# A change to a kernel

A Trainium2 kernel in raw Bass. Each change is traced through the code before it is run; then its result is given, and at the end why.

## The inputs

From the reference program:

~~~python
kernel_name = 'mk_decoder_postln_d1_seqx_r8_f45a67'
~~~

The reference program's inputs, by name, type and shape:

~~~text
x: float32 [64, 64, 128]
ctx_1024: float32 [64, 64, 128]
L0_attn_w_qc: float32 [128, 32]
L0_attn_w_qup: float32 [32, 512]
L0_attn_w_k: float32 [128, 64]
L0_attn_w_v: float32 [128, 64]
L0_attn_g_qnorm: float32 [64]
L0_attn_g_knorm: float32 [64]
L0_attn_w_gate: float32 [64, 3]
L0_attn_b_gate: float32 [3]
L0_attn_sink_logit: float32 [8]
L0_attn_w_out_group: float32 [2, 256, 64]
L0_attn_w_out: float32 [128, 128]
L0_xattn_Wq: float32 [128, 128]
L0_xattn_bq: float32 [128]
L0_xattn_Wk: float32 [128, 128]
L0_xattn_bk: float32 [128]
L0_xattn_Wv: float32 [128, 128]
L0_xattn_bv: float32 [128]
L0_xattn_Wo: float32 [128, 128]
L0_xattn_bo: float32 [128]
L0_ffn_norm_scale: float32 [128]
L0_ffn_gate_w: float32 [128, 8]
L0_ffn_gate_b: float32 [8]
L0_ffn_mlp1_w: float32 [8, 128, 512]
L0_ffn_mlp1_b: float32 [8, 512]
L0_ffn_mlp2_w: float32 [8, 256, 128]
L0_ffn_mlp2_b: float32 [8, 128]
~~~

## The kernel

This version passes the check below. Parts that the changes do not touch are left out, as marked.

~~~python
import numpy as np
import concourse.bass as bass
from concourse import mybir
from concourse.alu_op_type import AluOpType as ALU
from contextlib import ExitStack
F32 = mybir.dt.float32
BF16 = mybir.dt.bfloat16
F32R = mybir.dt.float32r
U32 = mybir.dt.uint32
HIGH = 0xFFFFF000
ACT = mybir.ActivationFunctionType
AX = mybir.AxisListType
P = 128
T = 64
NEG = -1.0e30
class Count:
    def __init__(self, eng, sem):
        self.eng, self.sem, self.n, self.shift = eng, sem, 0, None
    def add(self, ins):
        self.n += 1
        ins.then_inc(self.sem, 1)
        return self.n
    def upto(self, n):
        self.eng.wait_ge(self.sem, n if self.shift is None else self.shift + n)
    def settle(self):
        self.upto(self.n)
class Tile:
    def __init__(self, at, lag):
        i, u, unroll, tiles = at
        self.i, self.c, self.unroll = i, u - lag, unroll
        self.static = isinstance(i, int)
        self.t = i * unroll + self.c
        self.live = not self.static or 0 <= self.t < tiles
        self.u2, self.u4 = self.c % 2, self.c % 4
    def wait(self, eng, sem, per=1):
        eng.wait_ge(sem, (self.t + 1) * per)
    def free(self, eng, sem, ahead, per=1):
        if not self.static or self.t >= ahead:
# ... lines 39 to 41 left out
    def wait_ring(self, eng, sems, per, back=0):
        if not self.static or self.t >= back:
            n = len(sems)
            eng.wait_ge(self.ring(sems, back), (self.i * (self.unroll // n) + (self.c - back) // n + 1) * per)
def carry(eng, passed):
    eng.sem_inc(passed, 1)
def pipeline(eng, slot, tiles, lags, unroll, counts=()):
    first = -(-(lags + 2) // unroll)
    for s in range(first * unroll):
        before = [c.n for c in counts]
        slot((s // unroll, s % unroll, unroll, tiles))
    per = [unroll * (c.n - b) for c, b in zip(counts, before)]
    rounds = tiles // unroll
    assert tiles % unroll == 0 and rounds > first
    start = [c.n for c in counts]
    with eng.Fori(first, rounds) as i:
        for c, p in zip(counts, per):
            c.shift = (i - first) * p
        for u in range(unroll):
            slot((i, u, unroll, tiles))
    for c, p, b in zip(counts, per, start):
        assert c.n - b == p, (c.n - b, p)
        c.n, c.shift = b + p * (rounds - first), None
# ... lines 65 to 71 stand in the diff
    with ExitStack() as ctx:
        def sb(name, shape, dt=F32):
            return ctx.enter_context(nc.sbuf_tensor("a_" + name, shape, dt))
        def sem(name):
            return ctx.enter_context(nc.semaphore("a_" + name))
        wqcT = sb("wqcT", [32, P])
        wqup = sb("wqup", [32, H * D])
        wqkv = sb("wqkv", [P, H * D + 2 * D])
        wogT = sb("wogT", [D, 2, 256])
        wout = sb("wout", [D, 2, P])
# ... lines 82 to 94 left out
        idf = sb("idf", [P, P])
# ... lines 96 to 109 left out
        VB = sb("VB", [P, 4, 2, P])
# ... lines 111 to 132 left out
        E = sb("E", [P, 4, H, D])
# ... lines 134 to 142 left out
        ps = ctx.enter_context(nc.psum_tensor("a_ps", [P, 8, 512], F32))
# ... lines 144 to 151 left out
        loaded = sem("loaded")
        made = sem("made")
# ... lines 154 to 167 left out
        NLOAD = 18
        block = ctx.enter_context(nc.Block())
        @block.sync
        def _(sp):
            loads = [
                (wqcT[:, :], w_qcT), (wqup[:, :], w_qup),
                (wqkv[:, H * D:H * D + D], w_k), (wqkv[:, H * D + D:], w_v),
                (wogT[:, :, :], w_ogT.rearrange("g i f -> i g f")),
                (wout[:, :, :], w_out.rearrange("(g i) n -> i g n", g=2)),
                (gq[:, :], g_q.partition_broadcast(P)), (gk[:, :], g_k.partition_broadcast(P)),
                (gqc[0:D, :], g_q.rearrange("(d a) -> d a", a=1)), (gqc[D:P, :], g_q.rearrange("(d a) -> d a", a=1)),
                (wgate[0:D, :], w_gate), (wgate[D:P, :], w_gate),
                (bg[:, :], b_gate.partition_broadcast(P)), (snk[:, :], sink.partition_broadcast(P)),
                (cos[:, :], rope_cos), (sin[:, :], rope_sin), (maskf[:, :], mask), (idf[:, :], ident),
            ]
            assert len(loads) == NLOAD
            for dst, src in loads:
# ... lines 185 to 190 stand in the diff
                    sp.dma_start(xTt[:, a.u2, :], xT[:, bass.ds(a.t * P, P)]).then_inc(a.ring(xT_in), 16)
                b = Tile(at, 1)
                if b.live:
                    b.wait(sp, v_copied)
                    carry(sp, sp_passed)
                    sp.dma_start(v_dram[bass.ds(b.t * P, P), :], vs[:, b.u2, :]).then_inc(b.ring(v_kept), 16)
                e = Tile(at, 5)
                if e.live:
                    e.wait_ring(sp, v_kept, 16)
                    carry(sp, sp_passed)
                    e.free(sp, summed, 4)
                    carry(sp, sp_passed)
                    for q in range(2):
                        for h in range(2):
                            sp.dma_start(VB[D * h:D * h + D, e.u4, q, D * h:D * h + D],
                                         v_dram[bass.ds(e.t * P + D * q, D), :]).then_inc(e.ring(v_spread), 16)
# ... lines 207 to 212 left out
                if g.live:
                    g.wait(sp, x1_done)
                    carry(sp, sp_passed)
                    sp.dma_start(x1[bass.ds(g.t * P, P), :], xo[:, g.u2, :]).then_inc(g.ring(stored), 16)
            pipeline(sp, slot, tiles, LAG + 1, U)
            for k in stored:
                sp.wait_ge(k, 16 * tiles // 2)
        @block.tensor
        def _(pe):
            pe.wait_ge(loaded, 16 * NLOAD)
# ... lines 223 to 229 left out
            pe.wait_ge(made, 1)
            def slot(at):
# ... lines 232 to 247 left out
                if h.live:
                    h.wait(pe, mixed)
                    h.free(pe, PT_copied, 1)
                    for c in range(4):
                        last = nc.tensor.transpose(
                            ps_PT[:, c * P:(c + 1) * P],
                            Pm[:, h.u2, 2 * c:2 * c + 2, :].rearrange("p h d -> p (h d)"), idf[:, :])
                    last.then_inc(P_turned, 1)
                if d.live:
# ... lines 257 to 260 left out
                    for c in range(4):
                        nc.tensor.transpose(ps_qT[:, c * P:(c + 1) * P],
                                            qk[:, d.u4, 2 * c:2 * c + 2, :].rearrange("p h d -> p (h d)"), idf[:, :])
                    nc.tensor.transpose(ps_kT, kd[:, d.u2, :, :].rearrange("p h d -> p (h d)"),
                                        idf[:, :]).then_inc(turned, 1)
# ... lines 266 to 282 left out
                if h.live:
# ... lines 284 to 286 left out
                    for q in range(2):
                        last = nc.tensor.matmul(
                            ps_mT.rearrange("p (c t) -> p c t", c=4)[:, :, D * q:D * q + D],
                            VB[:, h.u4, q, :], PT[:, :, D * q:D * q + D], start=True, stop=True)
                    last.then_inc(summed, 1)
            pipeline(pe, slot, tiles, LAG, U)
        @block.scalar
        def _(act):
# ... lines 295 to 298 left out
            act.sem_inc(weights, 1)
            def slot(at):
# ... lines 301 to 316 left out
                if e.live:
                    e.wait(act, maxed)
                    e.free(act, mixed, 4)
                    for g in range(H):
                        last = nc.scalar.activation(E[:, e.u4, g, :], ps_Sh[:, g // 4, g % 4, 0:D], ACT.Exp,
# ... lines 322 to 335 left out
                if h.live:
                    h.wait(act, summed)
                    h.free(act, y_done, 1)
                    nc.scalar.activation(mT[:, :, :].rearrange("p c t -> p (c t)"), ps_mT,
                                         ACT.Copy).then_inc(mT_copied, 1)
            pipeline(act, slot, tiles, LAG, U)
        @block.gpsimd
        def _(pool):
            n = Count(pool, pool_n)
# ... lines 345 to 350 stand in the diff
            def slot(at):
                b, e, f, k = (Tile(at, n) for n in (1, 4, 6, 8))
                if b.live:
                    b.wait(pool, kq_copied)
                    b.free(pool, roped, 1)
                    q = qk[:, b.u4, :, :]
                    G.tensor_tensor(tb[:, :, 0:16], q[:, :, 16:32],
                                    sin[:, 0:16].unsqueeze(1).to_broadcast([P, 9, 16]), ALU.mult)
                    G.tensor_tensor(tb[:, :, 16:32], q[:, :, 0:16],
                                    sin[:, 16:32].unsqueeze(1).to_broadcast([P, 9, 16]),
                                    ALU.mult).then_inc(sined, 1)
                if e.live:
                    e.wait(pool, scores_kept)
                    e.free(pool, small_exp, 2)
                    c = n.add(G.tensor_tensor(gl[:, :, :], s5[:, e.u2, :, 2:5],
                                              rinv[:, e.u4, 0:H].unsqueeze(2).to_broadcast([P, H, 3]), ALU.mult))
                    n.upto(c)
                    G.tensor_tensor(arg[:, e.u2, :, 4:7], nbg[:, :].unsqueeze(1).to_broadcast([P, H, 3]),
                                    gl[:, :, :], ALU.subtract).then_inc(gate_args, 1)
                if f.live:
                    f.wait(pool, mixing)
                    f.free(pool, P_turned, 2)
                    c = n.add(G.tensor_tensor(
                        Pm[:, f.u2, :, :], E[:, f.u4, :, :],
# ... lines 375 to 377 left out
                    G.tensor_tensor(
                        Pv, Pv, pc[:, f.u2, :, :].rearrange("p h n -> p (h n)").unsqueeze(2)
                        .to_broadcast([P, 2 * H, 32]), ALU.add).then_inc(mixed, 1)
                if k.live:
                    k.wait(pool, ln_var)
                    G.tensor_tensor(rs[:, k.u2, :], ve[:, k.u2, :], halfneg[:, 0:1], ALU.pow).then_inc(ln_rstd, 1)
                if b.live:
                    b.wait(pool, mean_sq)
                    b.free(pool, exped, 4)
                    G.tensor_tensor(rinv[:, b.u4, :], ms[:, b.u2, :], halfneg[:, 0:9], ALU.pow).then_inc(inv_rms, 1)
                    b.wait(pool, inv_rms)
                    G.tensor_tensor(sc8[:, b.u4, :], rinv[:, b.u4, 0:H], root[:, :], ALU.mult).then_inc(scales, 1)
            pipeline(pool, slot, tiles, LAG, U, [n])
        @block.vector
        def _(dve):
            n = Count(dve, dve_n)
            V = nc.vector
            n.add(V.memset(VB[:, :, :, :], 0.0))
            n.add(V.memset(KB[:, :, :, :, :], 0.0))
            dve.wait_ge(loaded, 16 * NLOAD)
            n.add(V.tensor_copy(idb[:, :], idf[:, :]))
# ... lines 399 to 402 left out
            n.settle()
# ... lines 404 to 407 left out
            n.settle()
            dve.sem_inc(made, 1)
            def slot(at):
                b, c, d, e, f, k, l = (Tile(at, m) for m in (1, 2, 3, 4, 5, 8, 9))
                if l.live:
                    l.wait(dve, ln_rstd)
                    l.wait_ring(dve, stored, 16, back=2)
                    V.tensor_scalar(xo[:, l.u2, :], r[:, l.u2, :], mv[:, l.u2, 0:1], rs[:, l.u2, 0:1],
                                    ALU.subtract, ALU.mult).then_inc(x1_done, 1)
# ... lines 417 to 458 left out
                if e.live:
                    n.upto(n_mc)
                    n.add(V.tensor_tensor(arg[:, e.u2, :, 0:2], un[:, :, :],
                                          mc[:, :].unsqueeze(2).to_broadcast([P, H, 2]), ALU.subtract))
                    n_arg = n.add(V.tensor_tensor(arg[:, e.u2, :, 2], snk[:, :], mc[:, :], ALU.subtract))
# ... lines 464 to 467 left out
                if e.live:
                    n.upto(n_arg)
                    dve.sem_inc(args, 1)
# ... lines 471 to 510 left out
                    n.add(V.tensor_tensor(a1[:, :], a1[:, :], a2[:, :], ALU.add))
                    n.upto(n_gs)
                    n_rg = n.add(V.reciprocal(rg[:, :], gs[:, :]))
                if f.live:
                    n.upto(n_rg)
                    f.free(dve, mixed, 2)
                    n.add(V.tensor_tensor(pa[:, f.u2, :], a1[:, :], rg[:, :], ALU.mult))
                    n.add(V.tensor_tensor(a3[:, :], a3[:, :], rg[:, :], ALU.mult))
                    n.settle()
                    V.scalar_tensor_tensor(pc[:, f.u2, :, :], ex[:, f.u2, :, 0:2], 1.0 / 32,
# ... lines 521 to 527 stand in the diff
        def sb(name, shape, dt=F32):
# ... lines 529 to 549 stand in the diff
        PT = sb("PT", [P, 8, P])
        rz = sb("rz", [P, H])
        o = sb("o", [P, 2, P])
        oT = sb("oT", [P, 2, P])
        xb = sb("xb", [P, 2, P])
        xr = sb("xr", [P, 2, P])
        r = sb("r", [P, 2, P])
        st = sb("st", [P, 6])
        mv = sb("mv", [P, 2, 2])
        ve = sb("ve", [P, 2, 1])
        rs = sb("rs", [P, 2, 1])
        xo = sb("xo", [P, 2, P])
        ps = ctx.enter_context(nc.psum_tensor("x_ps", [P, 8, 512], F32))
        ps_x, ps_y = ps[:, 0, 0:P], ps[:, 0, P:2 * P]
        ps_q, ps_k, ps_oT = ps[:, 1, 0:P], ps[:, 1, P:2 * P], ps[:, 1, 2 * P:3 * P]
        ps_v = ps[:, 2, 0:2 * P].rearrange("p (b f) -> p b f", b=2)
# ... lines 566 to 573 stand in the diff
            sem(n) for n in ("x_turned", "x1T_ready", "projected", "q_ready", "k_ready", "v_ready"))
        k_spread, scored, shifted, exped = sem("k_spread"), sem("scored"), sem("shifted"), sem("exped")
        P_turned, PT_ready, summed, normed = sem("P_turned"), sem("PT_ready"), sem("summed"), sem("normed")
        o_turned, oT_ready, y_done, residual, y_added = (
            sem(n) for n in ("o_turned", "oT_ready", "y_done", "residual", "y_added"))
# ... lines 579 to 595 stand in the diff
                    a.free(sp, x_turned, 2)
                    carry(sp, sp_passed)
                    sp.dma_start(xa[:, a.u2, :], x1[bass.ds(a.t * P, P), :]).then_inc(a.ring(xa_in), 16)
                    a.free(sp, projected, 4)
                    carry(sp, sp_passed)
                    sp.dma_start(ct[:, a.u4, :], ctxT[:, bass.ds(a.t * P, P)]).then_inc(a.ring(ct_in), 16)
                if h.live:
                    h.free(sp, residual, 2)
                    carry(sp, sp_passed)
                    sp.dma_start(xb[:, h.u2, :], x1[bass.ds(h.t * P, P), :]).then_inc(h.ring(xb_in), 16)
                if l.live:
                    l.wait(sp, x2_done)
                    carry(sp, sp_passed)
                    sp.dma_start(x2[bass.ds(l.t * P, P), :], xo[:, l.u2, :]).then_inc(l.ring(stored), 16)
            pipeline(sp, slot, tiles, LAG + 1, U)
            for k in stored:
# ... lines 612 to 621 stand in the diff
                a, b, d, f, h, k = (Tile(at, n) for n in (0, 1, 3, 5, 7, 8))
                if h.live:
                    h.wait(pe, normed)
                    h.free(pe, oT_ready, 1)
                    before = Tile(at, 2)
                    if before.live:
                        before.wait(pe, q_ready)
                        before.wait(pe, k_ready)
                    nc.tensor.transpose(ps_oT, o[:, h.u2, :], idf[:, :]).then_inc(o_turned, 1)
                if k.live:
# ... lines 632 to 636 left out
                    nc.tensor.matmul(ps_y, oT[:, k.u2, :], wo[:, :], start=True, stop=True).then_inc(y_done, 1)
                if d.live:
# ... lines 639 to 641 left out
                    for g in range(4):
                        for q in range(2):
                            last = nc.tensor.matmul(
                                ps_S[T * q:T * q + T, 4 * g:4 * g + 4, :].rearrange("p h k -> p (h k)"),
                                qz[:, d.u4, g, T * q:T * q + T],
                                KB[:, d.u2, q, :, :].rearrange("p h k -> p (h k)"), start=True, stop=True)
                    last.then_inc(scored, 1)
                if f.live:
                    f.wait(pe, exped)
                    f.free(pe, PT_ready, 1)
                    for c in range(8):
                        last = nc.tensor.transpose(ps_PT[:, c, :],
                                                   E[:, f.u2, 2 * c:2 * c + 2, :].rearrange("p h k -> p (h k)"),
                                                   idf[:, :])
                    last.then_inc(P_turned, 1)
                if a.live:
# ... lines 658 to 661 left out
                    nc.tensor.transpose(ps_x, xa[:, a.u2, :], idf[:, :]).then_inc(x_turned, 1)
                if b.live:
# ... lines 664 to 670 left out
                    nc.tensor.matmul(ps_q, wq[:, :], x1T[:, b.u2, :], start=True, stop=True)
                    nc.tensor.matmul(ps_k, wk[:, :], ct[:, b.u4, :], start=True, stop=True)
                    for q in range(2):
                        for g in range(2):
                            last = nc.tensor.matmul(ps_v[T * g:T * g + T, q, :], ct[:, b.u4, T * q:T * q + T],
                                                    wv[:, :], start=True, stop=True)
                    last.then_inc(projected, 1)
                if f.live:
# ... lines 679 to 681 left out
                    for c in range(8):
                        for q in range(2):
                            last = nc.tensor.matmul(ps_O[T * q:T * q + T, c, :], PT[:, c, T * q:T * q + T],
                                                    VB[:, f.u4, q, c, :], start=True, stop=True)
                    last.then_inc(summed, 1)
            pipeline(pe, slot, tiles, LAG, U)
        @block.scalar
        def _(act):
            def slot(at):
# ... lines 691 to 695 left out
                if e.live:
                    e.wait(act, shifted)
                    e.free(act, P_turned, 2)
                    nc.scalar.activation(E[:, e.u2, :, :], sh[:, e.u2, :, :], ACT.Exp,
# ... lines 700 to 708 left out
                if b.live:
                    b.wait(act, projected)
                    b.free(act, scored, 4)
                    for g in range(4):
                        s = slice(32 * g, 32 * g + 32)
                        last = nc.scalar.activation(qz[s, b.u4, g, :], ps_q[s, :], ACT.Identity, bias=bqc[s, :])
                    last.then_inc(q_ready, 1)
                    b.free(act, k_spread, 2)
                    nc.scalar.activation(kT[:, b.u2, :], ps_k, ACT.Identity, bias=bkc[:, :]).then_inc(k_ready, 1)
                    b.free(act, summed, 4)
                    for g in range(2):
                        s = slice(T * g, T * g + T)
                        last = nc.scalar.activation(
                            VB[s, b.u4, :, :, D * g:D * g + D],
# ... lines 723 to 735 stand in the diff
                    k.wait(pool, ln_var)
                    nc.gpsimd.tensor_tensor(rs[:, k.u2, :], ve[:, k.u2, :], halfneg[:, :],
                                            ALU.pow).then_inc(ln_rstd, 1)
                if h.live:
                    h.wait_ring(pool, xb_in, 16)
                    h.free(pool, y_added, 2)
                    nc.gpsimd.tensor_tensor(xr[:, h.u2, :], xb[:, h.u2, :], bob[:, :], ALU.add).then_inc(residual, 1)
            pipeline(pool, slot, tiles, LAG, U)
        @block.vector
# ... lines 745 to 763 stand in the diff
                    l.wait(dve, ln_rstd)
                    l.wait_ring(dve, stored, 16, back=2)
                    V.tensor_scalar(xo[:, l.u2, :], r[:, l.u2, :], mv[:, l.u2, 0:1], rs[:, l.u2, 0:1],
                                    ALU.subtract, ALU.mult).then_inc(x2_done, 1)
                if g.live:
                    g.wait(dve, summed)
                    n_rz = n.add(V.reciprocal(rz[:, :].rearrange("p (c h) -> p c h", h=2), ps_O[:, :, 16:18]))
                if k.live:
                    k.wait(dve, y_done)
                    k.wait(dve, residual)
# ... lines 774 to 787 left out
                if d.live:
                    n.upto(n_mx)
                    d.free(dve, exped, 2)
                    V.tensor_tensor(sh[:, d.u2, :, :], ps_S, mx[:, :].unsqueeze(2).to_broadcast([P, H, T]),
                                    ALU.subtract).then_inc(shifted, 1)
                if k.live:
                    n.upto(n_st)
                    carry(dve, dve_passed)
                    n_mv = n.add(V.bn_aggr(mv[:, k.u2, :], st[:, :]))
                if c.live:
                    c.wait(dve, k_ready)
                    c.free(dve, scored, 2)
                    V.tensor_tensor(KB[:, c.u2, :, :, :],
                                    kT[:, c.u2, :].rearrange("p (b k) -> p b k", b=2).unsqueeze(2).to_broadcast([P, 2, 4, T]),
                                    hm[:, :].unsqueeze(1).unsqueeze(3).to_broadcast([P, 2, 4, T]),
                                    ALU.mult).then_inc(k_spread, 1)
                if k.live:
# ... lines 805 to 811 stand in the diff
    units = tiles // K
    with ExitStack() as ctx:
        def sb(name, shape, dt=F32):
# ... lines 815 to 835 stand in the diff
        ss = sb("ss", [P, 2, K])
        ms = sb("ms", [P, K])
        rr = sb("rr", [P, 2, K])
        t = sb("t", [P, K, P])
        tT = sb("tT", [P, 2, N])
        tTc = sb("tTc", [P, N])
        tTh = sb("tTh", [P, 2, N], F32R)
        tTl = sb("tTl", [P, 2, N], F32R)
        lg = sb("lg", [P, K, E])
        m1, m2, r1, r2, df = (sb(n_, [P, K]) for n_ in ("m1", "m2", "r1", "r2", "df"))
        eq, oh1, oh2, l2 = (sb(n_, [P, K, E]) for n_ in ("eq", "oh1", "oh2", "l2"))
        p1 = sb("p1", [P, K])
        p2 = sb("p2", [P, K])
        we = sb("we", [P, 2, K, E])
        wT = sb("wT", [E, K, P])
# ... lines 851 to 855 left out
        h = sb("h", [P, E, 2, N])
        st = sb("st", [P, K, 6])
        mv = sb("mv", [P, 2, K, 2])
        ve = sb("ve", [P, 2, K])
        rs = sb("rs", [P, 2, K])
        xo = sb("xo", [P, 2, K, P])
        ps = ctx.enter_context(nc.psum_tensor("m_ps", [P, 8, 512], F32))
        ps_g = ps[:, 0:2, :].rearrange("p a (j n) -> p a j n", j=2)
        ps_l = ps[:, 2:4, :].rearrange("p a (j n) -> p a j n", j=2)
        ps_y = ps[:, 4:6, 0:N].rearrange("p a (k n) -> p a k n", k=K)
        ps_t = ps[:, 6, 0:N]
# ... lines 867 to 873 stand in the diff
        logits, logit_gap, shares, routed, w_turned, wT_ready, biased, acc_ready = (
            sem(k) for k in ("logits", "logit_gap", "shares", "routed", "w_turned", "wT_ready", "biased", "acc_ready"))
        up, glu_ready, lin_ready, clipped, gated, prod_ready, act_ready, down, added = (
            sem(k) for k in ("up", "glu_ready", "lin_ready", "clipped", "gated", "prod_ready", "act_ready", "down", "added"))
# ... lines 878 to 887 stand in the diff
        def product(dst, w_high, w_low, t_high, t_low):
            nc.tensor.matmul(dst, w_high, t_high, start=True, stop=False)
            nc.tensor.matmul(dst, w_high, t_low, start=False, stop=False)
            return nc.tensor.matmul(dst, w_low, t_high, start=False, stop=True)
# ... lines 892 to 899 stand in the diff
                    a.free(sp, acc_ready, 2)
                    carry(sp, sp_passed)
                    sp.dma_start(x[:, a.u2, :, :], x2[bass.ds(a.t * N, N), :].rearrange("(k p) d -> p k d", p=P))\
                        .then_inc(a.ring(x_in), 16)
                if d.live:
                    d.wait(sp, out_done)
                    carry(sp, sp_passed)
                    sp.dma_start(out[bass.ds(d.t * N, N), :].rearrange("(k p) d -> p k d", p=P), xo[:, d.u2, :, :])\
                        .then_inc(d.ring(stored), 16)
            pipeline(sp, slot, units, LAG + 1, U)
            for k in stored:
# ... lines 911 to 918 stand in the diff
                    if b.live:
                        if e == 0:
                            b.wait(pe, tT_split, 2)
                        step(pe, b, glu_ready, e, 2)
                        step(pe, b, lin_ready, e, 2)
                        for half, ps_up in ((0, ps_g), (1, ps_l)):
                            for j in range(2):
                                last = product(ps_up[:, e % 2, j, :], W1h[:, e, half, j * P:(j + 1) * P],
                                               W1l[:, e, half, j * P:(j + 1) * P], tTh[:, b.u2, :], tTl[:, b.u2, :])
                        last.then_inc(up, 1)
                    if a.live and e == 3:
# ... lines 930 to 932 left out
                        for k in range(K):
                            last = nc.tensor.transpose(ps_t[:, k * P:(k + 1) * P], t[:, k, :], idf[:, :])
                        last.then_inc(t_turned, 1)
                    if a.live and e == 5:
                        a.wait(pe, tT_ready)
                        a.free(pe, acc_ready, 1)
                        for k in range(K):
                            last = nc.tensor.matmul(ps_lg[:, k, :], tT[:, a.u2, k * P:(k + 1) * P], gw[:, :],
                                                    start=True, stop=True)
                        last.then_inc(logits, 1)
                    if b.live and e == 1:
                        b.wait(pe, routed)
                        for k in range(K):
                            last = nc.tensor.transpose(ps_wT[:, k, :], we[:, b.u2, k, :], idf[:, :])
                        last.then_inc(w_turned, 1)
                    if b.live and e == 3:
                        b.wait(pe, wT_ready)
                        for k in range(K):
                            last = nc.tensor.matmul(ps_b[:, k, :], wT[:, k, :], B2[:, :], start=True, stop=True)
                        last.then_inc(biased, 1)
                    o, oe = (b, e - 4) if e >= 4 else (c, e + 4)
                    if o.live:
                        step(pe, o, act_ready, oe)
                        step(pe, o, added, oe, 2)
                        for k in range(K):
                            for j in range(2):
                                last = nc.tensor.matmul(ps_y[:, oe % 2, k, :], h[:, oe, j, k * P:(k + 1) * P],
                                                        W2[:, oe, j, :], start=(j == 0), stop=(j == 1))
# ... lines 961 to 963 left out
        def _(act):
            act.wait_ge(made, 3)
            def slot(at):
                a, b = Tile(at, 0), Tile(at, 1)
                for e in range(E):
# ... lines 969 to 986 left out
                    if a.live and e == 4:
                        a.wait(act, t_turned)
                        a.free(act, tT_split, 2, 2)
                        a.free(act, logits, 2)
                        nc.scalar.activation(tT[:, a.u2, :], ps_t, ACT.Copy, scale=ns[:, :]).then_inc(tT_ready, 1)
# ... lines 992 to 1003 left out
        def _(pool):
            nc.gpsimd.memset(halfneg[:, :], -0.5).then_inc(pool_n, 1)
            pool.wait_ge(pool_n, 1)
            def slot(at):
                a, b, d = (Tile(at, n_) for n_ in (0, 1, 2))
                for e in range(E):
# ... lines 1010 to 1017 left out
                                                ALU.pow).then_inc(ln_rstd, 1)
                    o, oe = (b, e - 1) if e >= 1 else (d, 7)
                    if o.live:
                        step(pool, o, gated, oe)
                        step(pool, o, down, oe, E)
                        step(pool, o, prod_ready, oe)
                        nc.gpsimd.tensor_tensor(h[:, oe, :, :], pr[:, oe % 4, :, :], sg[:, oe % 4, :, :],
                                                ALU.mult).then_inc(act_ready, 1)
            pipeline(pool, slot, units, LAG, U)
        @block.vector
# ... lines 1028 to 1042 stand in the diff
                def route(e, step_):
                    bc = lambda v: v.unsqueeze(2).to_broadcast([P, K, E])
                    rb = rt[:, :].unsqueeze(1).to_broadcast([P, K, E])
                    at_ = (e, step_)
                    if at_ == (0, 0):
                        a.wait(dve, squared)
                        a.free(dve, inv_rms, 1)
                        V.tensor_scalar(ms[:, :], ss[:, a.u2, :], 1.0 / P, 1e-5, ALU.mult, ALU.add).then_inc(mean_sq, 1)
                    if at_ == (2, 0):
                        a.wait(dve, inv_rms)
# ... lines 1053 to 1056 left out
                    if at_ == (5, 0):
                        a.wait(dve, logits)
                        n.add(V.tensor_tensor(lg[:, :, :], ps_lg, gb[:, :].unsqueeze(1).to_broadcast([P, K, E]),
                                              ALU.add))
                    if at_ == (5, 1):
                        n.settle()
                        n.add(V.tensor_reduce(m1[:, :], lg[:, :, :], AX.X, ALU.max))
                    if at_ == (5, 2):
                        n.settle()
                        for k in range(K):
                            n.add(V.scalar_tensor_tensor(eq[:, k, :], lg[:, k, :], m1[:, k:k + 1], rt[:, :],
                                                         ALU.is_equal, ALU.mult))
                    if at_ == (6, 0):
                        n.settle()
                        n.add(V.tensor_reduce(r1[:, :], eq[:, :, :], AX.X, ALU.max))
                    if at_ == (6, 1):
                        n.settle()
                        n.add(V.tensor_tensor(oh1[:, :, :], rb, bc(r1[:, :]), ALU.is_equal))
                        n.settle()
                        n.add(V.scalar_tensor_tensor(l2[:, :, :], oh1[:, :, :], -3.0e38, lg[:, :, :], ALU.mult, ALU.add))
                    if at_ == (6, 2):
                        n.settle()
                        n.add(V.tensor_reduce(m2[:, :], l2[:, :, :], AX.X, ALU.max))
                    if at_ == (7, 0):
                        n.settle()
                        V.tensor_tensor(df[:, :], m1[:, :], m2[:, :], ALU.subtract).then_inc(logit_gap, 1)
                        for k in range(K):
                            n.add(V.scalar_tensor_tensor(eq[:, k, :], l2[:, k, :], m2[:, k:k + 1], rt[:, :],
                                                         ALU.is_equal, ALU.mult))
                    if at_ == (7, 1):
                        n.settle()
                        n.add(V.tensor_reduce(r2[:, :], eq[:, :, :], AX.X, ALU.max))
                    if at_ == (7, 2):
                        n.settle()
                        a.wait(dve, shares, 2)
                        for k in range(K):
                            n.add(V.tensor_scalar(oh1[:, k, :], rt[:, :], r1[:, k:k + 1], p1[:, k:k + 1],
                                                  ALU.is_equal, ALU.mult))
                            n.add(V.tensor_scalar(oh2[:, k, :], rt[:, :], r2[:, k:k + 1], p2[:, k:k + 1],
                                                  ALU.is_equal, ALU.mult))
                        n.settle()
                        V.tensor_tensor(we[:, a.u2, :, :], oh1[:, :, :], oh2[:, :, :], ALU.add).then_inc(routed, 1)
                for e in range(E):
# ... lines 1100 to 1116 left out
                    o, oe = (b, e - 1) if e >= 1 else (c, E - 1)
                    if o.live:
# ... lines 1119 to 1121 left out
                        V.scalar_tensor_tensor(pr[:, oe % 4, :, :], xg[:, oe % 4, :, :], 7.0, xl[:, oe % 4, :, :],
                                               ALU.subtract, ALU.mult).then_inc(prod_ready, 1)
# ... lines 1124 to 1134 left out
                    if a.live and e == 5:
                        a.wait(dve, tT_ready)
                        a.free(dve, tT_split, 1, 2)
                        n.add(V.tensor_scalar(tTc[:, :].bitcast(U32), tT[:, a.u2, :].bitcast(U32), HIGH, None,
                                              ALU.bitwise_and))
                    if a.live and e == 6:
                        n.settle()
                        a.free(dve, up, 2, E)
                        V.tensor_copy(tTh[:, a.u2, :], tTc[:, :]).then_inc(tT_split, 1)
                        V.tensor_tensor(tTl[:, a.u2, :], tT[:, a.u2, :], tTc[:, :],
                                        ALU.subtract).then_inc(tT_split, 1)
                    if a.live:
                        route(e, 2)
                    if c.live and e == 4:
                        step(dve, c, added, E - 1)
                        for k in range(K):
                            n.add(V.bn_stats(st[:, k, :], acc[:, c.u2, k, :]))
                    if c.live and e == 5:
                        n.settle()
# ... lines 1154 to 1156 left out
                    if c.live and e == 6:
                        n.settle()
                        V.tensor_scalar(ve[:, c.u2, :], mv[:, c.u2, :, 1], 1e-5, None, ALU.add).then_inc(ln_var, 1)
                    if c.live and e == 7:
                        c.wait(dve, ln_rstd)
                        c.wait_ring(dve, stored, 16, back=2)
                        for k in range(K):
                            last = V.tensor_scalar(xo[:, c.u2, k, :], acc[:, c.u2, k, :], mv[:, c.u2, k, 0:1],
                                                   rs[:, c.u2, k:k + 1], ALU.subtract, ALU.mult)
                        last.then_inc(out_done, 1)
            pipeline(dve, slot, units, LAG, U, [n])
def build(nc, ap, out):
    rows = ap["x"].shape[0]
    tiles = rows // P
# ... lines 1171 to 1183 stand in the diff
    ang = np.arange(T, dtype=np.float32)[:, None] * inv[None, :]
    c, s = np.cos(ang).astype(np.float32), np.sin(ang).astype(np.float32)
    return np.tile(np.concatenate([c, c], 1), (2, 1)), np.tile(np.concatenate([-s, s], 1), (2, 1))
def mask_table():
    q = np.arange(P)[:, None] % T
    k = np.arange(T)[None, :]
    keys = np.where(k <= q, 0.0, NEG)
    blocks = np.where((np.arange(2)[None, :] + 1) * 32 - 1 <= q, 0.0, NEG)
    one = np.concatenate([keys, blocks, np.zeros((P, 3))], 1)
    return np.tile(one, (1, 4)).astype(np.float32)
def head_mask_table():
    return (np.arange(P)[:, None] // 8 % 4 == np.arange(4)[None, :]).astype(np.float32)
def rank_table():
    return np.broadcast_to(8.0 - np.arange(8), (P, 8)).astype(np.float32)
_OUT = (64, 64, 128)
def kernel(**inputs):
# ... lines 1200 to 1204 left out
    arrays = {
        "x": x, "xT": x.T, "ctxT": g["ctx_1024"].reshape(-1, P).T,
        "w_qcT": g["L0_attn_w_qc"].T, "w_ogT": g["L0_attn_w_out_group"].transpose(0, 2, 1),
        "w1": g["L0_ffn_mlp1_w"].reshape(8, P, 256, 2).transpose(1, 0, 3, 2),
        "b1": g["L0_ffn_mlp1_b"].reshape(8, 2, P, 2).transpose(2, 0, 3, 1),
        "w2": g["L0_ffn_mlp2_w"].reshape(8, 2, P, P).transpose(2, 0, 1, 3),
        "rope_cos": cos, "rope_sin": sin, "mask": mask_table(), "head_mask": head_mask_table(),
        "rank_table": rank_table(), "ident": np.eye(P, dtype=np.float32),
    }
    for new, old in (("w_qup", "attn_w_qup"), ("w_k", "attn_w_k"), ("w_v", "attn_w_v"), ("g_q", "attn_g_qnorm"),
                     ("g_k", "attn_g_knorm"), ("w_gate", "attn_w_gate"), ("b_gate", "attn_b_gate"),
                     ("sink", "attn_sink_logit"), ("w_out", "attn_w_out"), ("Wq", "xattn_Wq"), ("bq", "xattn_bq"),
                     ("Wk", "xattn_Wk"), ("bk", "xattn_bk"), ("Wv", "xattn_Wv"), ("bv", "xattn_bv"),
                     ("Wo", "xattn_Wo"), ("bo", "xattn_bo"), ("norm_scale", "ffn_norm_scale"),
                     ("gate_w", "ffn_gate_w"), ("gate_b", "ffn_gate_b"), ("b2", "ffn_mlp2_b")):
# ... lines 1220 to 1222 left out
    ap = {k: nc.dram_tensor(f"in_{k}", v.shape, mybir.dt.from_np(v.dtype), kind="ExternalInput").ap()
          for k, v in arrays.items()}
    out = nc.dram_tensor("out_x", (x.shape[0], P), F32, kind="ExternalOutput").ap()
# ... lines 1226 to 1228 left out
~~~

## The check

Each version is built for the chip and then run in the instruction-level simulator with its race detector on. The run must end, and the outputs must be finite and agree with the reference within bounds. A version can fail by a data race, a semaphore race, a deadlock, NaN or inf, wrong values, a read of memory that it has not written, or a refusal by the build. The simulator fills memory that was never written with NaN and refuses most reads of bytes that still belong to an earlier tile.

## Change 1, to the kernel above

~~~diff
--- before.py
+++ after.py
@@ -65,7 +65,7 @@
     for s in range(tiles, tiles + lags):
         slot((s // unroll, s % unroll, unroll, tiles))
 def attention(nc, x, xT, w_qcT, w_qup, w_k, w_v, g_q, g_k, w_gate, b_gate, sink, w_ogT, w_out,
-              rope_cos, rope_sin, mask, ident, v_dram, x1, tiles):
+              rope_cos, rope_sin, mask, ident, v_dram, x1, tiles, later):
     H, D, W = 8, 64, 69
     GW = 4 * W
     LAG, U = 9, 4
@@ -185,6 +185,9 @@
                 sp.dma_start(dst, src).then_inc(loaded, 16)
             def slot(at):
                 a = Tile(at, 0)
+                if a.static and a.live:
+                    for dst, src in later.loads[2 * a.t:2 * a.t + 2]:
+                        sp.dma_start(dst, src).then_inc(later.loaded, 16)
                 if a.live:
                     a.free(sp, projected, 2)
                     carry(sp, sp_passed)
@@ -345,6 +348,13 @@
             G = nc.gpsimd
             n.add(G.memset(halfneg[:, :], -0.5))
             n.add(G.memset(root[:, :], D ** -0.5))
+            G.memset(later.qz[:, :, :, :], 0.0).then_inc(later.cleared, 1)
+            G.memset(later.VB[:, :, :, :, :], 0.0).then_inc(later.cleared, 1)
+            G.memset(later.ones[:, :], 1.0).then_inc(later.cleared, 1)
+            pool.wait_ge(later.cleared, 3)
+            for g in range(2):
+                G.memset(later.VB[T * g:T * g + T, :, :, :, 16 + g:17 + g], 1.0).then_inc(later.cleared, 1)
+                pool.wait_ge(later.cleared, 4 + g)
             pool.wait_ge(loaded, 16 * NLOAD)
             n.add(G.tensor_scalar(nbg[:, :], bg[:, :], -1.0, None, ALU.mult))
             n.settle()
@@ -521,7 +531,46 @@
                                            a3[:, :].unsqueeze(2).to_broadcast([P, H, 2]),
                                            ALU.mult, ALU.mult).then_inc(mixing, 1)
             pipeline(dve, slot, tiles, LAG, U, [n])
-def cross_attention(nc, x1, ctxT, Wq, bq, Wk, bk, Wv, bv, Wo, bo, head_mask, ident, x2, tiles):
+class Later:
+    def __init__(self, nc, ctx, ap):
+        E, I = 8, 256
+        def sb(name, shape, dt=F32):
+            return ctx.enter_context(nc.sbuf_tensor("l_" + name, shape, dt))
+        self.idf = sb("idf", [P, P])
+        self.wq, self.wk, self.wv, self.wo = (sb(n, [P, P]) for n in ("wq", "wk", "wv", "wo"))
+        self.bqc, self.bkc, self.bvc = (sb(n, [P, 1]) for n in ("bqc", "bkc", "bvc"))
+        self.bor = sb("bor", [1, P])
+        self.ones = sb("ones", [1, P])
+        self.hm = sb("hm", [P, 4])
+        self.qz = sb("qz", [P, 4, 4, P])
+        self.VB = sb("VB", [P, 4, 2, 8, 64])
+        self.W1 = sb("W1", [P, E, 2, I])
+        self.W1c = sb("W1c", [P, E, 2, I])
+        self.W1h = sb("W1h", [P, E, 2, I], F32R)
+        self.W1l = sb("W1l", [P, E, 2, I], F32R)
+        self.B1 = sb("B1", [P, E, 2, 2])
+        self.W2 = sb("W2", [P, E, 2, P])
+        self.B2 = sb("B2", [E, P])
+        self.ns = sb("ns", [P, 1])
+        self.gw = sb("gw", [P, E])
+        self.gb = sb("gb", [P, E])
+        self.rt = sb("rt", [P, E])
+        self.loaded = ctx.enter_context(nc.semaphore("l_loaded"))
+        self.cleared = ctx.enter_context(nc.semaphore("l_cleared"))
+        self.W1_split = ctx.enter_context(nc.semaphore("l_W1_split"))
+        col = "(d a) -> d a"
+        self.loads = [
+            (self.idf[:, :], ap["ident"]),
+            (self.wq[:, :], ap["Wq"]), (self.wk[:, :], ap["Wk"]), (self.wv[:, :], ap["Wv"]), (self.wo[:, :], ap["Wo"]),
+            (self.bqc[:, :], ap["bq"].rearrange(col, a=1)), (self.bkc[:, :], ap["bk"].rearrange(col, a=1)),
+            (self.bvc[:, :], ap["bv"].rearrange(col, a=1)), (self.bor[:, :], ap["bo"].rearrange("(a d) -> a d", a=1)),
+            (self.hm[:, :], ap["head_mask"]),
+            (self.W1[:, :, :, :], ap["w1"]), (self.W2[:, :, :, :], ap["w2"]), (self.B1[:, :, :, :], ap["b1"]),
+            (self.B2[:, :], ap["b2"]), (self.ns[:, :], ap["norm_scale"].rearrange(col, a=1)),
+            (self.gw[:, :], ap["gate_w"]), (self.gb[:, :], ap["gate_b"].partition_broadcast(P)),
+            (self.rt[:, :], ap["rank_table"])]
+        self.all_loaded = 16 * len(self.loads)
+def cross_attention(nc, x1, ctxT, x2, tiles, later):
     H, D, T = 16, 8, 64
     LAG, U = 9, 4
     with ExitStack() as ctx:
@@ -529,21 +578,17 @@
             return ctx.enter_context(nc.sbuf_tensor("x_" + name, shape, dt))
         def sem(name):
             return ctx.enter_context(nc.semaphore("x_" + name))
-        wq, wk, wv, wo = (sb(n, [P, P]) for n in ("wq", "wk", "wv", "wo"))
-        bqc, bkc, bvc = (sb(n, [P, 1]) for n in ("bqc", "bkc", "bvc"))
-        bor, borow = sb("bor", [1, P]), sb("borow", [1, P])
-        ones = sb("ones", [1, P])
+        wq, wk, wv, wo, idf, hm = later.wq, later.wk, later.wv, later.wo, later.idf, later.hm
+        bqc, bkc, bvc, bor = later.bqc, later.bkc, later.bvc, later.bor
+        ones, qz, VB = later.ones, later.qz, later.VB
+        borow = sb("borow", [1, P])
         bob = sb("bob", [P, P])
-        hm = sb("hm", [P, 4])
-        idf = sb("idf", [P, P])
         halfneg = sb("halfneg", [P, 1])
         xa = sb("xa", [P, 2, P])
         ct = sb("ct", [P, 4, P])
         x1T = sb("x1T", [P, 2, P])
-        qz = sb("qz", [P, 4, 4, P])
         kT = sb("kT", [P, 2, P])
         KB = sb("KB", [P, 2, 2, 4, T])
-        VB = sb("VB", [P, 4, 2, 8, 64])
         mx = sb("mx", [P, H])
         sh = sb("sh", [P, 2, H, T])
         E = sb("E", [P, 2, H, T])
@@ -566,8 +611,8 @@
         ps_S = ps[:, 3:5, :].rearrange("p a (h k) -> p (a h) k", k=T)
         ps_PT = ps[:, 5:7, :].rearrange("p a (c t) -> p (a c) t", t=P)
         ps_O = ps[:, 7, :].rearrange("p (c n) -> p c n", n=64)
-        loaded, made, bias_sum, bias_row, bias_all = (sem(n) for n in ("loaded", "made", "bias_sum", "bias_row", "bias_all"))
-        bias_done = sem("bias_done")
+        bias_sum, bias_row, bias_all = (sem(n) for n in ("bias_sum", "bias_row", "bias_all"))
+        bias_done, W1_cut = sem("bias_done"), sem("W1_cut")
         xa_in, xb_in, stored = ([sem(f"{k}{i}") for i in range(2)] for k in ("xa_in", "xb_in", "stored"))
         ct_in = [sem(f"ct_in{i}") for i in range(4)]
         x_turned, x1T_ready, projected, q_ready, k_ready, v_ready = (
@@ -579,17 +624,9 @@
         ln_var, ln_rstd, x2_done = sem("ln_var"), sem("ln_rstd"), sem("x2_done")
         dve_n, act_n, pool_n = sem("dve_n"), sem("act_n"), sem("pool_n")
         sp_passed, dve_passed = sem("sp_passed"), sem("dve_passed")
-        col = "(d a) -> d a"
-        loads = [(wq[:, :], Wq), (wk[:, :], Wk), (wv[:, :], Wv), (wo[:, :], Wo),
-                 (bqc[:, :], bq.rearrange(col, a=1)), (bkc[:, :], bk.rearrange(col, a=1)),
-                 (bvc[:, :], bv.rearrange(col, a=1)), (bor[:, :], bo.rearrange("(a d) -> a d", a=1)),
-                 (hm[:, :], head_mask), (idf[:, :], ident)]
-        NLOAD = len(loads)
         block = ctx.enter_context(nc.Block())
         @block.sync
         def _(sp):
-            for dst, src in loads:
-                sp.dma_start(dst, src).then_inc(loaded, 16)
             def slot(at):
                 a, h, l = (Tile(at, n) for n in (0, 7, 10))
                 if a.live:
@@ -612,10 +649,10 @@
                 sp.wait_ge(k, 16 * tiles // 2)
         @block.tensor
         def _(pe):
-            pe.wait_ge(loaded, 16 * NLOAD)
+            pe.wait_ge(later.loaded, later.all_loaded)
+            pe.wait_ge(later.cleared, 5)
             nc.tensor.matmul(ps_x[0:1, :], bvc[:, :], wo[:, :], start=True, stop=True).then_inc(bias_sum, 1)
             pe.wait_ge(bias_row, 1)
-            pe.wait_ge(made, 1)
             nc.tensor.matmul(ps_q, ones[:, :], borow[:, :], start=True, stop=True).then_inc(bias_all, 1)
             pe.wait_ge(bias_done, 1)
             def slot(at):
@@ -723,13 +760,18 @@
                             ps_v[s, :, :].rearrange("p b (c d) -> p b c d", d=2 * D)[:, :, :, D * g:D * g + D],
                             ACT.Copy)
                     last.then_inc(v_ready, 1)
-            act.wait_ge(made, 1)
+            act.wait_ge(later.loaded, later.all_loaded)
+            act.wait_ge(later.cleared, 5)
             pipeline(act, slot, tiles, LAG, U)
         @block.gpsimd
         def _(pool):
             nc.gpsimd.memset(halfneg[:, :], -0.5).then_inc(pool_n, 1)
             pool.wait_ge(pool_n, 1)
             pool.wait_ge(bias_done, 1)
+            pool.wait_ge(W1_cut, 1)
+            nc.gpsimd.tensor_copy(later.W1h[:, :, :, :], later.W1c[:, :, :, :]).then_inc(later.W1_split, 1)
+            nc.gpsimd.tensor_tensor(later.W1l[:, :, :, :], later.W1[:, :, :, :], later.W1c[:, :, :, :],
+                                    ALU.subtract).then_inc(later.W1_split, 1)
             def slot(at):
                 h, k = Tile(at, 7), Tile(at, 8)
                 if k.live:
@@ -745,19 +787,13 @@
         def _(dve):
             n = Count(dve, dve_n)
             V = nc.vector
-            n.add(V.memset(qz[:, :, :, :], 0.0))
-            n.add(V.memset(VB[:, :, :, :, :], 0.0))
-            n.add(V.memset(ones[:, :], 1.0))
-            n.settle()
-            for g in range(2):
-                n.add(V.memset(VB[T * g:T * g + T, :, :, :, 2 * D + g:2 * D + g + 1], 1.0))
-            n.settle()
-            dve.sem_inc(made, 1)
-            dve.wait_ge(loaded, 16 * NLOAD)
+            dve.wait_ge(later.loaded, later.all_loaded)
             dve.wait_ge(bias_sum, 1)
             V.tensor_tensor(borow[:, :], ps_x[0:1, :], bor[:, :], ALU.add).then_inc(bias_row, 1)
             dve.wait_ge(bias_all, 1)
             V.tensor_copy(bob[:, :], ps_q).then_inc(bias_done, 1)
+            V.tensor_scalar(later.W1c[:, :, :, :].bitcast(U32), later.W1[:, :, :, :].bitcast(U32), HIGH, None,
+                            ALU.bitwise_and).then_inc(W1_cut, 1)
             def slot(at):
                 c, d, g, k, l = (Tile(at, m) for m in (2, 3, 6, 8, 9))
                 if l.live:
@@ -805,7 +841,7 @@
                     n.upto(n_mv)
                     V.tensor_scalar(ve[:, k.u2, :], mv[:, k.u2, 1:2], 1e-5, None, ALU.add).then_inc(ln_var, 1)
             pipeline(dve, slot, tiles, LAG, U, [n])
-def experts(nc, x2, norm_scale, gate_w, gate_b, w1, b1, w2, b2, rank_table, ident, out, tiles):
+def experts(nc, x2, out, tiles, later):
     E, I, K = 8, 256, 2
     LAG, U = 2, 2
     N = K * P
@@ -815,21 +851,11 @@
             return ctx.enter_context(nc.sbuf_tensor("m_" + name, shape, dt))
         def sem(name):
             return ctx.enter_context(nc.semaphore("m_" + name))
-        W1 = sb("W1", [P, E, 2, I])
-        W1c = sb("W1c", [P, E, 2, I])
-        W1h = sb("W1h", [P, E, 2, I], F32R)
-        W1l = sb("W1l", [P, E, 2, I], F32R)
-        B1 = sb("B1", [P, E, 2, 2])
+        W1h, W1l, B1, W2, B2 = later.W1h, later.W1l, later.B1, later.W2, later.B2
+        ns, gw, gb, rt, idf = later.ns, later.gw, later.gb, later.rt, later.idf
         B1g = sb("B1g", [P, E, 2])
         B1l = sb("B1l", [P, E, 2])
         s7 = sb("s7", [P, 1])
-        W2 = sb("W2", [P, E, 2, P])
-        B2 = sb("B2", [E, P])
-        ns = sb("ns", [P, 1])
-        gw = sb("gw", [P, E])
-        gb = sb("gb", [P, E])
-        rt = sb("rt", [P, E])
-        idf = sb("idf", [P, P])
         halfneg = sb("halfneg", [P, K])
         x = sb("x", [P, 2, K, P])
         sq = sb("sq", [P, K, P])
@@ -867,7 +893,7 @@
         ps_lg = ps[:, 7, 0:K * E].rearrange("p (k e) -> p k e", e=E)
         ps_wT = ps[0:E, 6, N:2 * N].rearrange("p (k n) -> p k n", k=K)
         ps_b = ps[:, 7, N:2 * N].rearrange("p (k n) -> p k n", k=K)
-        loaded, made, W1_split, tT_split = sem("loaded"), sem("made"), sem("W1_split"), sem("tT_split")
+        made, tT_split = sem("made"), sem("tT_split")
         x_in, stored = ([sem(f"{k}{i}") for i in range(2)] for k in ("x_in", "stored"))
         squared, mean_sq, inv_rms, normed, t_turned, tT_ready = (
             sem(k) for k in ("squared", "mean_sq", "inv_rms", "normed", "t_turned", "tT_ready"))
@@ -878,10 +904,6 @@
         ln_var, ln_rstd, out_done = sem("ln_var"), sem("ln_rstd"), sem("out_done")
         dve_n, pool_n = sem("dve_n"), sem("pool_n")
         sp_passed, dve_passed = sem("sp_passed"), sem("dve_passed")
-        loads = [(W1[:, :, :, :], w1), (W2[:, :, :, :], w2), (B1[:, :, :, :], b1), (B2[:, :], b2),
-                 (ns[:, :], norm_scale.rearrange("(d a) -> d a", a=1)), (gw[:, :], gate_w),
-                 (gb[:, :], gate_b.partition_broadcast(P)), (rt[:, :], rank_table), (idf[:, :], ident)]
-        NLOAD = len(loads)
         def step(eng, tile, sem_, e, back=0):
             if not tile.static or tile.t * E + e >= back:
                 eng.wait_ge(sem_, tile.t * E + (e + 1 - back))
@@ -892,8 +914,6 @@
         block = ctx.enter_context(nc.Block())
         @block.sync
         def _(sp):
-            for dst, src in loads:
-                sp.dma_start(dst, src).then_inc(loaded, 16)
             def slot(at):
                 a, d = Tile(at, 0), Tile(at, 3)
                 if a.live:
@@ -911,8 +931,8 @@
                 sp.wait_ge(k, 16 * units // 2)
         @block.tensor
         def _(pe):
-            pe.wait_ge(loaded, 16 * NLOAD)
-            pe.wait_ge(W1_split, 2)
+            pe.wait_ge(later.loaded, later.all_loaded)
+            pe.wait_ge(later.W1_split, 2)
             def slot(at):
                 a, b, c = (Tile(at, n_) for n_ in (0, 1, 2))
                 for e in range(E):
@@ -1028,15 +1048,10 @@
         def _(dve):
             n = Count(dve, dve_n)
             V = nc.vector
-            dve.wait_ge(loaded, 16 * NLOAD)
+            dve.wait_ge(later.loaded, later.all_loaded)
             V.memset(s7[:, :], 7.0 * 1.702).then_inc(made, 1)
             V.tensor_scalar(B1g[:, :, :], B1[:, :, 0, :], -1.0, 7.0, ALU.mult, ALU.add).then_inc(made, 1)
             V.tensor_scalar(B1l[:, :, :], B1[:, :, 1, :], -1.0, -1.0, ALU.mult, ALU.add).then_inc(made, 1)
-            n.add(V.tensor_scalar(W1c[:, :, :, :].bitcast(U32), W1[:, :, :, :].bitcast(U32), HIGH, None,
-                                  ALU.bitwise_and))
-            n.settle()
-            V.tensor_copy(W1h[:, :, :, :], W1c[:, :, :, :]).then_inc(W1_split, 1)
-            V.tensor_tensor(W1l[:, :, :, :], W1[:, :, :, :], W1c[:, :, :, :], ALU.subtract).then_inc(W1_split, 1)
             def slot(at):
                 a, b, c = (Tile(at, m) for m in (0, 1, 2))
                 d = c
@@ -1171,13 +1186,13 @@
     def scratch(name, width):
         return nc.dram_tensor(name, (rows, width), F32, kind="Internal").ap()
     v_dram, x1, x2 = scratch("v_dram", T), scratch("x1_dram", P), scratch("x2_dram", P)
-    attention(nc, *(ap[k] for k in (
-        "x", "xT", "w_qcT", "w_qup", "w_k", "w_v", "g_q", "g_k", "w_gate", "b_gate", "sink", "w_ogT", "w_out",
-        "rope_cos", "rope_sin", "mask", "ident")), v_dram, x1, tiles)
-    cross_attention(nc, x1, *(ap[k] for k in (
-        "ctxT", "Wq", "bq", "Wk", "bk", "Wv", "bv", "Wo", "bo", "head_mask", "ident")), x2, tiles)
-    experts(nc, x2, *(ap[k] for k in (
-        "norm_scale", "gate_w", "gate_b", "w1", "b1", "w2", "b2", "rank_table", "ident")), out, tiles)
+    with ExitStack() as ctx:
+        later = Later(nc, ctx, ap)
+        attention(nc, *(ap[k] for k in (
+            "x", "xT", "w_qcT", "w_qup", "w_k", "w_v", "g_q", "g_k", "w_gate", "b_gate", "sink", "w_ogT", "w_out",
+            "rope_cos", "rope_sin", "mask", "ident")), v_dram, x1, tiles, later)
+        cross_attention(nc, x1, ap["ctxT"], x2, tiles, later)
+        experts(nc, x2, out, tiles, later)
 def rope_tables():
     half = 16
     inv = (np.float32(1.0) / np.float32(10000.0) ** (np.arange(half, dtype=np.float32) * np.float32(2.0) / np.float32(32))).astype(np.float32)
~~~

### Trace

1. The hunks in order.
- `attention` gains `later`.
- SP issues two `later.loads` entries per static live slot, each adding 16 to `later.loaded`.
- Pool in attention clears `later.qz` and `later.VB`, fills `later.ones` with 1.0, then writes the two ones columns, on `later.cleared`.
- `Later` holds weights, `qz`, `VB`, `W1`/`W1c`/`W1h`/`W1l` and three semaphores, all allocated outside the phases.
- `cross_attention` aliases them, and loses its loads, memsets, `loaded` and `made`; PE, ACT and DVE get new waits; DVE makes `W1c` on `W1_cut`; Pool makes `W1h` and `W1l` on `W1_split`.
- `experts` aliases, loses its loads and its split, and waits on the `later` semaphores.
- `build` wraps the three phases. No PSUM layout changes.

2. Are all 18 loads issued, once each? SP calls `pipeline(sp, slot, tiles, LAG + 1, U)` with lags 10 and unroll 4, so `first = -(-12 // 4)` = 3 and the static prologue runs s = 0..11. Here `i = s // unroll` is an int, so `a.static` holds and `a.t` = s. Output (64, 64, 128) gives 4096 rows, so 32 tiles. s=0 takes entries 0:2, s=4 takes 8:10, s=8 takes 16:18, and s=9..11 take empty slices. Inside `Fori` `i` is not an int, so `a.static` is false. The tail has s = 32..41, where `0 <= self.t < tiles` fails. The list counts 1 ident, 4 matrices, 4 biases, `hm`, then `W1`, `W2`, `B1`, `B2`, `ns`, `gw`, `gb`, `rt`: 18. The sum is 288, and `self.all_loaded = 16 * len(self.loads)` is 288. Nothing is missed or doubled.

3. Can a wait on `later.loaded` be met by the wrong increments? DMAs in flight share this semaphore, and the Trainium skill's DMA page warns that an intermediate value says nothing about which bytes landed. Every wait asks for the full 288, with exactly 288 ever posted, so only complete landing satisfies it. No clear of it appears in the printed lines.

4. `later.cleared`. Pool issues three memsets, then `pool.wait_ge(later.cleared, 3)`. The later `VB` columns 16 and 17 overlap the zeroed bytes, and other Q7 progress is not a barrier, but the wait at 3 needs all three completions. Then g=0 writes partitions 0..63, column 16, and waits for 4; g=1 writes partitions 64..127, column 17, and waits for 5. The old code had `2 * D + g` with cross D = 8, so 16 + g agrees. `T` in attention is not rebound (`H, D, W = 8, 64, 69`), so the module's 64 is used. Operands are SBUF only, which Pool may write.

5. Who touches `qz`, `VB` and `ones` first in cross attention? ACT writes `qz[s, b.u4, g, :]` and `VB[s, b.u4, ...]`; it now has `act.wait_ge(later.cleared, 5)` just before its pipeline. PE reads `ones` in the bias matmul after `pe.wait_ge(later.cleared, 5)`. `qz` quarters that ACT does not write keep zero: for g, only partitions 32g..32g+31 are written, as before. In `VB`, ACT writes `D * g:D * g + D`, which is columns 0..15, so the ones stay. Attention's own `VB` is named `a_VB`, a separate tensor from `l_VB`. Ordered.

6. Removed `loaded` and `made` waits in cross attention. DVE waits 288 before reading `bor` and later `hm`. PE waits 288 before `bvc`, `wo`, `wq` and `idf`. ACT waits 288 before `bqc` and `bkc`. Pool reads `bob` after `bias_done`. `borow` needs `bias_row`, still waited. The printed cross code no longer names `made` or `loaded`. Is there a cycle? Attention Pool clears without depending on cross, SP issues each slot's loads before that slot's waits and waits in attention on nothing of cross, PE gives `bias_sum`, DVE `bias_row`, PE `bias_all`, DVE `bias_done`. The chain moves forward.

7. The Count on DVE in cross. The memset adds disappear, so `n` starts at 0 where it earlier held five. `pipeline` takes differences (`c.n - b`), and `upto` uses the same `self.n`; a shift of the origin changes each wait and its increment together.

8. The split. DVE runs `tensor_scalar(later.W1c.bitcast(U32), later.W1.bitcast(U32), HIGH, None, ALU.bitwise_and).then_inc(W1_cut, 1)` after its wait on 288. Pool waits `W1_cut` 1, then copies `W1c` to `W1h` and subtracts into `W1l`. Pool has no direct wait on `later.loaded` although it reads `W1`. Is that open? The DVE instruction started only after 288, and its completion is what raises `W1_cut`; so the DMA write precedes Pool's read. `W1h` and `W1l` do not overlap, neither is read by the other, and all operands of both start at partition 0, so the two adjacent Pool instructions need no wait between them.

9. Legality of those operands. Each view is [128, 8, 2, 256] fp32, F32R or, for the bitwise op, U32, contiguous, 4-byte elements, in SBUF; no PSUM on Pool. The bitwise op stays on DVE. Pool does only a copy and a subtract. The masked value has its low 12 bits zero, so conversion to F32R loses nothing beyond the earlier DVE version; the subtraction is exact in fp32 and its output goes to the same F32R type. The skill describes the ordinary Pool elementwise path as fp32. It does not say whether F32R output from Pool has a special rule, so a small doubt remains for the build.

10. Experts. PE waits `later.loaded` 288 and `later.W1_split` 2; the only two increments are Pool's, in the preceding phase, so both halves are complete. ACT waits `made` 3, which DVE raises after 288; `ns` is thereby ordered as well. `s7`, `B1g` and `B1l` keep their writers. DVE no longer has the split's `n.settle()`; could it read `B1g` unguarded? Lines 1100 to 1134 are partly left out; the printed DVE reads there are of `xg` and `xl`, and ACT, which waits `made`, precedes `glu_ready`. `rt`, `gb` readers on DVE follow the wait on 288. The Count begins at 0 and its first printed `settle` follows an `add`.

11. Space. `Later` per partition: `W1` and its three forms 65,536; `VB` 16,384; `qz` 8,192; `W2` 8,192; five 128-column squares 2,560; `B2`, `bor`, `ones` 1,536; the rest about 260. That is near 102,700 bytes, leaving about 110,000 of roughly 212,992. Experts already held about 66,000 of its own beside the weights, so it gains only some 29,000, to near 169,000. Cross adds about 45,000 of its own. Attention's list is partly left out, so the total cannot be formed; the printed ones (`E` 8,192, `VB` 4,096, weights near 8,000) are modest. The outer tensors are allocated first and live in the enclosing `ExitStack`, so inner releases do not free them.

12. Lifetimes across blocks. Even loads still in flight when attention's block ends would write only `l_` tensors, which no phase-local tensor aliases, and every consumer is ordered behind the full 288. `x1` and `x2` handoffs keep their `stored` waits at the end of SP.

13. Weighing. No certain fault appears. The remaining doubts are attention's hidden SBUF total and F32R output on Pool. The riskiest new access is Pool's read of `later.W1` in the subtract, closed by `pool.wait_ge(W1_cut, 1)` behind DVE's `dve.wait_ge(later.loaded, later.all_loaded)`. The forecast is a pass.

Verdict before the run: it passes the check (chance of passing: 86 in 100).

### Result

The version passed the check.

## Why change 1 passed

A near version failed with a data race:

~~~text
RaceCondition: Serialization hazard (Pool instruction with Q7 core 0 writing SBUF partitions 64-79 then Pool instruction with Q7 core 4 writing SBUF partitions 64-79): the earlier instruction is Pool instruction #11 and engine Pool is only synchronized with Pool instructions through #9 when the current instruction issues; two Q7 cores both reading, or both writing, the same 16 SBUF partitions at the same time can corrupt data and hang the Pool engine (seen on trn2 hardware). Make the Pool engine wait for the earlier instruction's completion before it issues the current one.
Earlier instruction:
[cut]
~~~

From that version to this one:

~~~diff
--- before.py
+++ after.py
@@ -355,4 +355,5 @@
             for g in range(2):
                 G.memset(later.VB[T * g:T * g + T, :, :, :, 16 + g:17 + g], 1.0).then_inc(later.cleared, 1)
+                pool.wait_ge(later.cleared, 4 + g)
             pool.wait_ge(loaded, 16 * NLOAD)
             n.add(G.tensor_scalar(nbg[:, :], bg[:, :], -1.0, None, ALU.mult))
~~~

The weakest place is the new Pool block in `attention`. The memsets of `later.VB[T * g:T * g + T, ...]` start at partition 0 for g=0 and at 64 for g=1. Cores are counted from the operand's start, so in the second memset core 0 writes partitions 64-79, while in an operand starting at 0 those belong to core 4.

The deciding rule comes from the message: two Q7 cores both writing the same 16 partitions need a completion wait between the instructions. The Trainium skill's GPSIMD page adds that consecutive Pool instructions are no barrier between cores.

Here `pool.wait_ge(later.cleared, 3)` separates the start-0 memsets from the half memsets. `pool.wait_ge(later.cleared, 4 + g)`, which is 5 at g=1, separates the second half memset from what follows. The near version lacks only that line, and its message names core 0 then core 4 on 64-79, with Pool synchronized only through #9. Likely #11 is the g=1 memset and the later one is the full-height `G.tensor_scalar(nbg[:, :], ...)`; `pool.wait_ge(loaded, 16 * NLOAD)` counts DMAs and does not cover a memset. Their bytes differ, so a check for overlapping data would miss it.

Before the change these memsets stood on DVE as `V.memset(VB[T * g:T * g + T, ...])`, where no Q7 cores are involved.

On a chip. No chip run of this version is shown, and a pass in the simulator leaves that open.

The trace in hindsight. The forecast was right. Step 4 decided it only partly: it recorded the waits for 3, 4 and 5, but justified only the wait at 3, by overlapping bytes, and never tested the g=1 memset against the next full-height Pool instruction.

Step 11 is false in these two numbers. "Cross adds about 45,000 of its own": the printed tensors total 37,052 bytes per partition. "it gains only some 29,000": `qz`, `VB`, four squares, `bor`, `ones`, `hm` and three bias columns give 27,676.

It gave no attention total, its 66,000 for experts rested on left-out lines, and step 10 partly did too. Step 13 calls Pool's read of `later.W1` the riskiest new access; the near version shows that it was the g=1 memset on Pool. The build passing settles the space doubt and the F32R output on Pool in step 9.

To carry over. When memsets move to Pool and one starts at a partition other than 0, check for a completion wait between it and each other Pool instruction that writes the same 16 partitions through another core, even where the bytes differ.
